# A change to a kernel

A Trainium2 kernel in raw Bass. Each change is traced through the code before it is run; then its result is given, and at the end why.

## The inputs

From the reference program:

~~~python
kernel_name = 'mk_adaln_d1_jaxref_r4_3e8f2e'
~~~

The reference program's inputs, by name, type and shape:

~~~text
L0_attn_x: float32 [4, 512, 512]
L0_attn_Wxproj: float32 [257, 512]
L0_attn_Winproj: float32 [128, 512]
L0_attn_Woutproj: float32 [512, 128]
L0_attn_conv_w: float32 [512, 1, 4]
L0_attn_conv_b: float32 [512]
L0_attn_A_log: float32 [128]
L0_attn_D: float32 [512]
L0_ffn_w_router: float32 [2, 512]
L0_ffn_w_fc: float32 [2, 2048, 512]
L0_ffn_w_proj: float32 [2, 512, 2048]
L0_c: float32 [4, 512]
L0_wmod: float32 [512, 3072]
~~~

## The kernel

This version passes the check below. Parts that the changes do not touch are left out, as marked.

~~~python
import concourse.bass as bass
from concourse import mybir
import numpy as np
from contextlib import ExitStack
F32 = mybir.dt.float32
F32R = mybir.dt.float32r
I32 = mybir.dt.int32
U32 = mybir.dt.uint32
ALU = mybir.AluOpType
ACT = mybir.ActivationFunctionType
P = 128
NB = 4
L = 512
DM = 512
S = 128
TAPS = 4
PAD = TAPS - 1
HID = 2048
NE = 2
TOK = NB * L
KT = DM // P
TJ = L // P
TILE = 256
SUB = TILE // P
NT = TOK // TILE + 1
ROWS = NT * TILE
HB = 256
# ... lines 28 to 34 stand in the diff
    def __init__(self, eng, sem):
        self.eng, self.sem, self.n = eng, sem, 0
    def mark(self, ins):
        ins.then_inc(self.sem, 1)
        self.n += 1
        return self.n
    def settle(self):
        self.eng.wait_ge(self.sem, self.n)
    def link(self, ins):
        self.mark(ins)
        self.settle()
def wait(eng, sem, count):
    if isinstance(count, int) and count <= 0:
        return
    eng.wait_ge(sem, count)
def build(nc, x, cT, wmod, wx, win, wout, conv_w, conv_b, A_log, Dvec, w_router, wffn, out):
    with ExitStack() as ctx:
        base = (nc.sbuf_base + 63) // 64 * 64
        def at(name, shape, dt, offset):
            return nc.alloc_sbuf_tensor_at(name, shape, dt, offset=base + offset)
        def sem(name):
            return ctx.enter_context(nc.semaphore(name))
        def psum(name):
# ... lines 58 to 64 stand in the diff
        AB = HM * TILE * 4
        o_a = o_acc + NT * SUB * DM * 4
        o_const = o_a + 5 * AB
        raw = at("raw", [P, CH, 512], F32, o_raw)
        Whi = at("Whi", [P, 2, CH, 512], F32R, o_whi)
# ... lines 70 to 72 left out
        acc = at("acc", [P, NT * SUB, DM], F32, o_acc)
        sorted_rows = at("sorted_rows", [P, NT * SUB, DM], F32, o_acc)
        alo = at("alo", [P, HM, TILE], F32R, o_a)
        ahi = at("ahi", [P, HM, TILE], F32R, o_a + AB)
# ... lines 77 to 85 stand in the diff
        def take(name, shape, dt=F32):
            o = cur[0]
            cur[0] += (int(np.prod(shape[1:])) * 4 + 31) // 32 * 32
# ... lines 89 to 95 stand in the diff
        lw = take("lw", [P, L])
        delta = take("delta", [P, L])
        dA = take("dA", [P, L])
        o_wr = cur[0]
        Bu = take("Bu", [P, L])
        hs = take("hs", [P, L])
        hT = take("hT", [P, KT, L + PAD])
        o_xc = cur[0]
# ... lines 104 to 126 stand in the diff
            o = cur[0]
            cur[0] += (int(np.prod(shape[1:])) * 4 + 31) // 32 * 32
            assert cur[0] <= top, cur[0] - top
            return at(name, shape, dt, o)
        ident = const("ident", [P, P])
# ... lines 132 to 138 stand in the diff
        cw = const("cw", [P, KT, TAPS])
        cb = const("cb", [P, KT])
        Dv = const("Dv", [P, KT])
# ... lines 142 to 149 stand in the diff
        ve = const("ve", [P, TJ])
        r0 = const("r0", [P, TJ])
# ... lines 152 to 155 left out
        st2 = const("st2", [P, TJ, 6])
        mv2 = const("mv2", [P, TJ, 2])
        ve2 = const("ve2", [P, TJ])
        r02 = const("r02", [P, TJ])
        lnv2 = const("lnv2", [P, TJ])
        tt2 = const("tt2", [P, TJ])
# ... lines 162 to 194 stand in the diff
        s_wm = [sem(f"wmod_landed{i}") for i in range(6)]
        s_small = sem("small_landed")
        s_wt = sem("mixer_weights_landed")
        s_wr = sem("router_landed")
        s_gbc = sem("ga_broadcast_landed")
        s_bc = sem("mod_broadcast_landed")
        s_md = sem("mod_stored")
        s_x = [sem(f"x_landed{b}") for b in range(NB)]
        s_raw = [sem("raw_fc_landed"), sem("raw_proj_landed")]
        s_xs = [sem(f"sorted_landed{i}") for i in range(NT)]
# ... lines 205 to 210 stand in the diff
        s_dconst = sem("dve_consts")
        s_sil = sem("silu_exp_done")
        s_silu = sem("silu_ready")
        s_mc = sem("mod_columns_done")
        s_cols = sem("mod_columns_ready")
# ... lines 216 to 225 stand in the diff
        s_l0 = sem("mixer_ln_step")
        s_r0 = sem("mixer_rstd_guess")
# ... lines 228 to 245 left out
        s_x2 = sem("x2_ready")
        s_ve2 = sem("expert_stats_ready")
# ... lines 248 to 251 left out
        s_lg = sem("margin_products_ready")
        s_h2m = sem("h2_scaled")
        s_h2 = sem("h2_ready_pool")
        s_h2d = sem("h2_ready_dve")
# ... lines 256 to 262 stand in the diff
        s_pos = sem("positions_ready")
        s_tid = sem("token_numbers_ready")
# ... lines 265 to 277 left out
        s_yy = [sem(f"y_done{s}") for s in range(SUB)]
        s_au = [sem("a_used0"), s_yy[SUB - 1]]
        s_yu = [sem(f"y_used{s}") for s in range(SUB)]
        s_fin = sem("final_steps")
        s_or = [sem(f"out_row_ready{s}") for s in range(SUB)]
        EARLY = {0: (0, 1, 2), 1: (3, 4, 5), 2: (6, 7)}
        DVE_H2 = (2, 3)
# ... lines 285 to 288 left out
        def _(sp):
            def load_wmod(n, row):
                sp.dma_start(wm[n][:, :, :], wmod[row]).then_inc(s_wm[n], 16)
            sp.dma_start(c_sb[:, :], cT).then_inc(s_c, 16)
            sp.dma_start(x_in[:, 0], x[0]).then_inc(s_x[0], 16)
            load_wmod(0, 1)
            load_wmod(1, 0)
            for dst, src in ((cw[:, :, :], conv_w), (cb[:, :], conv_b), (Dv[:, :], Dvec), (Al[:, :], A_log)):
                sp.dma_start(dst, src).then_inc(s_small, 16)
# ... lines 298 to 320 stand in the diff
                sp.wait_ge(s_x2, TJ * (b - 1))
                sp.dma_start(x_in[:, b % 2], x[b]).then_inc(s_x[b], 16)
            for i in range(2):
                sp.wait_ge(s_whi, 4 * i + 4)
                sp.wait_ge(s_wlo, 4 * i + 4)
                sp.dma_start(raw[:, 4 * i:4 * i + 4], wffn[1, :, 4 * i:4 * i + 4]).then_inc(s_raw[i], 16)
            sp.wait_ge(s_sc1, 16 * (NB * TJ + SUB))
            sp.wait_ge(s_x2, TJ * NB)
            for t in range(NT):
                sp.dma_start(sorted_rows[:, SUB * t:SUB * t + SUB],
                             rows_dram[TILE * t:TILE * t + TILE].rearrange("(s p) d -> p s d", p=P)).then_inc(s_xs[t], 16)
            with sp.Fori(2, NHB) as hb:
                for i in range(2):
                    sp.wait_ge(s_whi, CH * (hb - 1) + 4 * i + 4)
                    sp.wait_ge(s_wlo, CH * (hb - 1) + 4 * i + 4)
                    sp.dma_start(raw[:, 4 * i:4 * i + 4], wffn[hb, :, 4 * i:4 * i + 4]).then_inc(s_raw[i], 16)
# ... lines 337 to 393 stand in the diff
                    pool.wait_ge(s_n0, 2)
# ... lines 395 to 405 stand in the diff
                pool.indirect_dma_start(out=res_dram, out_offset=bass.IndirectOffsetOnAxis(ap=gapI[:, g:g + 1], axis=0),
                                        in_=gap[:, :], in_offset=None).then_inc(s_sc2, 16)
            pool.wait_ge(s_sc1, 16 * (NB * TJ + SUB))
# ... lines 409 to 421 stand in the diff
        def _(act):
            def guess1(b):
# ... lines 424 to 427 left out
            def normalize1(b):
                act.wait_ge(s_rs, b + 1)
                wait(act, s_zT, KT * b)
                for j in range(TJ):
                    act.activation(z[:, j, :], x_in[:, b % 2, j, :], ACT.Identity, bias=nm[:, j:j + 1],
                                   scale=rs[:, j:j + 1]).then_inc(s_z, 1)
            def modulate1(b):
                wait(act, s_cv, KT * b)
                wait(act, s_pb, 2 * b)
                for k in range(KT):
                    act.wait_ge(s_zT, KT * b + k + 1)
                    act.activation(hT[:, k, PAD:PAD + L], pT[k % 2][:, :], ACT.Identity,
                                   bias=cols[:, 0, k, b:b + 1], scale=cols[:, 1, k, b:b + 1]).then_inc(s_hT, 1)
# ... lines 441 to 458 left out
            def guess2(b):
                act.wait_ge(s_ve2, b + 1)
                act.activation(lnv2[:, :], ve2[:, :], ACT.Ln).then_inc(s_l2, 1)
                act.wait_ge(s_l2, b + 1)
                act.activation(r02[:, :], lnv2[:, :], ACT.Exp, scale=-0.5).then_inc(s_r2, 1)
            def normalize2(b):
# ... lines 465 to 480 stand in the diff
            act.wait_ge(s_c, 16)
            act.activation(sc[:, :], c_sb[:, :], ACT.Exp, scale=-1.0).then_inc(s_sil, 1)
            guess1(0)
# ... lines 484 to 490 stand in the diff
            log_part(0)
            act.wait_ge(s_An, 1)
# ... lines 493 to 499 stand in the diff
                    exp_minus_abs(b + 1)
                    log_part(b + 1)
# ... lines 502 to 507 left out
                if b + 2 < NB:
                    guess1(b + 2)
# ... lines 510 to 518 stand in the diff
            def high_rows(t):
                for s in range(SUB * t, SUB * t + SUB):
# ... lines 521 to 523 left out
            def job(hb, t):
                i = NT * hb + t
                for m in range(HM):
                    act.wait_ge(s_h[m], i + 1)
                    wait(act, s_q[m], i)
                    act.activation(relu_h[:, m, :], hP[m][:, 0:TILE], ACT.Relu).then_inc(s_relu[m], 1)
                for m in range(HM):
                    act.wait_ge(s_q[m], i + 1)
                    wait(act, s_au[m], i)
                    act.activation(ahi[:, m, :], twice_h[:, m, :], ACT.Square, scale=0.5).then_inc(s_ah[m], 1)
                    wait(act, s_al2[m], i)
                    act.activation(a_full[:, m, :], twice_h[:, m, :], ACT.Square, scale=0.5).then_inc(s_af[m], 1)
            high_rows(0)
# ... lines 537 to 545 stand in the diff
            with act.Fori(1, NHB - 1) as hb:
                job(hb, 0)
                act.wait_ge(s_yy[SUB - 1], NT * hb)
                for i in range(2):
                    with act.Fori(4 * i, 4 * i + 4) as c:
                        job(hb, c + 1)
                        act.wait_ge(s_raw[i], 16 * (hb + 2))
                        split(hb + 1, c)
            with act.Fori(0, NT) as t:
# ... lines 555 to 578 stand in the diff
                    for j in range(TJ):
                        if k == 0:
                            pe.wait_ge(s_z, TJ * b + j + 1)
                        mm = pe.transpose(pT[k % 2][:, P * j:P * j + P], z[:, j, P * k:P * k + P], ident[:, :])
                    mm.then_inc(s_zT, 1)
            def products(b):
                wait(pe, s_dl, b)
                for k in range(KT):
                    pe.wait_ge(s_hT, KT * b + k + 1)
                    mm = pe.matmul(pD[:, :], wdb[:, k, :], hT[:, k, PAD:PAD + L], start=(k == 0), stop=(k == KT - 1))
                mm.then_inc(s_pd, 1)
                wait(pe, s_hm, b)
                for n, bk in enumerate((pB, pC)):
                    for k in range(KT):
                        mm = pe.matmul(bk[:, :], wx_sb[:, k, S * n:S * n + S], hT[:, k, PAD:PAD + L],
# ... lines 594 to 600 left out
            def mixer_output(b):
# ... lines 602 to 604 left out
                for j in range(TJ):
# ... lines 606 to 611 left out
                    for m in range(KT):
                        mm = pe.matmul(pR[j % 2][:, P * m:P * m + P], xc[:, b % 2, m, tokens], diag[:, b, m, :],
                                       start=False, stop=(m == KT - 1))
                    mm.then_inc(s_y, 1)
            def prefix(b):
                pe.wait_ge(s_m1, b + 1)
                pe.wait_ge(s_x2, TJ * (b + 1))
# ... lines 619 to 637 stand in the diff
                mixer_output(b)
# ... lines 639 to 642 left out
            def transpose_rows(t):
                for s in range(SUB * t, SUB * t + SUB):
# ... lines 645 to 647 left out
                    for k in range(KT):
                        mm = pe.transpose(xP[s % 2][:, P * k:P * k + P], sorted_rows[:, s, P * k:P * k + P], ident[:, :])
                    mm.then_inc(s_xt, 1)
            PARTS = ((0, 0), (0, 1), (1, 0))
            W, XS, A = (Whi, Wlo), (XShi, XSlo), (ahi, alo)
# ... lines 653 to 730 left out
        def _(dve):
            own = Steps(dve, s_dve)
            def stats(rows, stt, mvt, vet, done):
                for j in range(TJ):
                    own.mark(dve.bn_stats(stt[:, j, :], rows(j)))
                own.settle()
                dve.sem_inc(s_pass, 1)
                for j in range(TJ):
                    own.mark(dve.bn_aggr(mvt[:, j, :], stt[:, j, :]))
                own.settle()
                dve.tensor_scalar(vet[:, :], mvt[:, :, 1], EPS, None, ALU.add).then_inc(done, 1)
# ... lines 742 to 756 left out
            def conv(b, tap, ks, done):
                for k in ks:
                    if tap == 0:
                        dve.wait_ge(s_y0, KT * b + k + 1)
                    else:
                        dve.wait_ge(s_dve, done[k])
                    ins = dve.scalar_tensor_tensor(xc[:, b % 2, k, :], hT[:, k, tap:tap + L],
                                                   cw[:, k, tap:tap + 1], xc[:, b % 2, k, :], ALU.mult, ALU.add)
                    if tap < PAD - 1:
                        done[k] = own.mark(ins)
                    else:
                        ins.then_inc(s_cv, 1)
# ... lines 769 to 774 left out
            def softplus(b):
                dve.wait_ge(s_lw, b + 1)
                own.link(dve.tensor_tensor(lw[:, :], lw[:, :], u[:, :], ALU.subtract))
                wait(dve, s_dA, b)
                dve.scalar_tensor_tensor(delta[:, :], pD[:, :], 0.0, lw[:, :], ALU.max, ALU.add).then_inc(s_dl, 1)
            def scan(b):
# ... lines 781 to 787 left out
                wait(dve, s_y, TJ * b)
                own.link(dve.tensor_tensor_scan(hs[:, :], dA[:, :], Bu[:, :], 0.0, ALU.mult, ALU.add))
                dve.wait_ge(s_pb, 2 * b + 2)
# ... lines 791 to 819 stand in the diff
                dve.wait_ge(s_m1, b + 1)
                own.link(dve.tensor_tensor(pos[:, :], m1[:, :], back[:, TJ * b:TJ * b + TJ], ALU.mult))
                own.link(dve.tensor_tensor(pos[:, :], pos[:, :], tokF[:, TJ * b:TJ * b + TJ], ALU.add))
# ... lines 823 to 826 left out
                dve.tensor_tensor(rank[:, :], rank[:, :], pR[0][:, 0:TJ], ALU.add).then_inc(s_rk, 1)
                dve.wait_ge(s_rk, b + 1)
                wait(dve, s_sc1, 16 * TJ * b)
                wait(dve, s_sc2, 16 * TJ * b)
# ... lines 831 to 859 stand in the diff
            dve.wait_ge(s_sil, 1)
# ... lines 861 to 870 stand in the diff
                if k < KT - 1:
# ... lines 872 to 902 stand in the diff
                wait(dve, s_sc2, 16 * TJ * b)
                taps = {}
# ... lines 905 to 914 left out
                if nxt:
                    conv(b + 1, 1, (2, 3), taps)
                    conv(b + 1, 2, range(KT), taps)
                stats2(b)
                if nxt:
# ... lines 920 to 944 stand in the diff
                    dve.wait_ge(s_xhi, s + 1)
                    dve.tensor_tensor(XSlo[:, :, P * s:P * s + P], xP[s % 2][:, :].rearrange("p (k t) -> p k t", k=KT),
                                      XShi[:, :, P * s:P * s + P].bitcast(F32), ALU.subtract).then_inc(s_xlo, 1)
            def twice(hb, t):
                i = NT * hb + t
                for m in range(HM):
                    dve.wait_ge(s_relu[m], i + 1)
                    wait(dve, s_af[m], i)
                    dve.tensor_tensor(twice_h[:, m, :], relu_h[:, m, :], hP[m][:, 0:TILE], ALU.add).then_inc(s_q[m], 1)
            def low(hb, t):
                i = NT * hb + t
                for m in range(HM):
                    dve.wait_ge(s_af[m], i + 1)
                    wait(dve, s_au[m], i)
                    dve.tensor_tensor(alo[:, m, :], a_full[:, m, :], ahi[:, m, :].bitcast(F32),
                                      ALU.subtract).then_inc(s_al2[m], 1)
            def accumulate(mode, hb, t):
                i = NT * hb + t
                for s in range(SUB):
                    dve.wait_ge(s_yy[s], i + 1)
                    sub = acc[:, bass.ds(SUB * t + s, 1), :].rearrange("p o d -> p (o d)")
                    if mode == "first":
                        dve.tensor_copy(sub, yP[s][:, :]).then_inc(s_yu[s], 1)
                    elif mode == "add":
                        dve.tensor_tensor(sub, sub, yP[s][:, :], ALU.add).then_inc(s_yu[s], 1)
                    else:
# ... lines 971 to 986 stand in the diff
                    low_rows(t + 1)
# ... lines 988 to 995 stand in the diff
                with dve.Fori(1, NT) as t:
                    twice(hb, t)
# ... lines 998 to 1007 stand in the diff
            accumulate("last", NHB - 1, NT - 1)
def kernel(**inputs):
# ... lines 1010 to 1012 left out
    def rows(m):
# ... lines 1014 to 1037 left out
~~~

## The check

Each version is built for the chip and then run in the instruction-level simulator with its race detector on. The run must end, and the outputs must be finite and agree with the reference within bounds. A version can fail by a data race, a semaphore race, a deadlock, NaN or inf, wrong values, a read of memory that it has not written, or a refusal by the build. The simulator fills memory that was never written with NaN and refuses most reads of bytes that still belong to an earlier tile.

## Change 1, to the kernel above

~~~diff
--- before.py
+++ after.py
@@ -28,7 +28,8 @@
 NHB = HID // HB
 HM = HB // P
 CH = 8
-ROW = 2 * DM + 8
+ROW = DM + 8
+MODW = 3 * DM + 8
 EPS = 1e-5
 NO_TOKEN = 2 * TOK - 1
 class Steps:
@@ -58,7 +59,7 @@
             return ctx.enter_context(nc.psum_tensor(name, [P, 512], F32))
         CHB = CH * 512 * 4
         o_raw, o_whi = 0, CHB
-        o_wlo = o_whi + CHB + TJ * ROW * 4
+        o_wlo = o_whi + CHB + 2 * TJ * ROW * 4
         o_xs = o_wlo + 2 * CHB
         XSB = KT * ROWS * 4
         o_acc = o_xs + 2 * XSB
@@ -77,9 +78,9 @@
         relu_h = at("relu_h", [P, HM, TILE], F32, o_a + 2 * AB)
         twice_h = at("twice_h", [P, HM, TILE], F32, o_a + 3 * AB)
         a_full = at("a_full", [P, HM, TILE], F32, o_a + 4 * AB)
-        res_row = [at(f"res_row{s}", [P, ROW], F32, o_raw + s * ROW * 4) for s in range(SUB)]
-        out_row = [at(f"out_row{s}", [P, DM], F32, o_raw + SUB * ROW * 4 + s * DM * 4) for s in range(SUB)]
-        res = at("res", [P, TJ, ROW], F32, o_whi + CHB)
+        res_row = [[at(f"res_row{o}_{s}", [P, ROW], F32, o_raw + (SUB * o + s) * ROW * 4) for s in range(SUB)] for o in range(2)]
+        gb_row = [[at(f"gb_row{o}_{s}", [P, DM], F32, o_whi + (SUB * o + s) * DM * 4) for s in range(SUB)] for o in range(2)]
+        res = at("res", [P, 2, TJ, ROW], F32, o_whi + CHB)
         z = at("z", [P, TJ, DM], F32, o_wlo + CHB)
         h2 = at("h2", [P, TJ, DM], F32, o_wlo + CHB + TJ * DM * 4)
         cur = [o_xs]
@@ -89,7 +90,7 @@
             assert cur[0] <= o_const, cur[0] - o_const
             return at(name, shape, dt, o)
         o_bc = cur[0]
-        bc = take("bc", [P, NB, 3, DM])
+        bc = take("bc", [P, NB, MODW])
         x_in = take("x_in", [P, 2, TJ, DM])
         u = take("u", [P, L])
         w1 = take("w1", [P, L])
@@ -104,23 +105,17 @@
         xc = take("xc", [P, 2, KT, L])
         diag = take("diag", [P, NB, KT, P])
         woutg = take("woutg", [P, NB, DM])
-        margin_w = take("margin_w", [P, NB, DM])
         wx_sb = take("wx_sb", [P, KT, 2 * S + 1])
         wdb = take("wdb", [P, KT, P])
         win_sb = take("win_sb", [P, KT, S])
         wout_sb = take("wout_sb", [P, DM])
-        gap = at("gap", [P, ROW], F32, o_a)
-        assert cur[0] <= o_a + 5 * AB
-        gap_over = cur[0] > o_a
-        if gap_over:
-            gap = take("gap2", [P, ROW])
+        junk = take("junk", [P, DM])
         slots = [o_bc, o_bc + KT * 2048, o_bc + 2 * KT * 2048, o_whi + CHB, o_whi + CHB + KT * 2048, o_xc + KT * 2048]
         wm = [at(f"wm{n}", [P, KT, 512], F32, o) for n, o in enumerate(slots)]
         wr = at("wr", [P, NE, DM], F32, o_wr)
         ga_bc = at("ga_bc", [P, NB, DM], F32, o_wlo + CHB + TJ * DM * 4)
         modrow = at("modrow", [NB, 4, DM], F32, o_raw)
-        row_sg = at("row_sg", [NB, DM], F32, o_raw + 4 * DM * 4)
-        row_ab = at("row_ab", [NB, DM], F32, o_raw + 5 * DM * 4)
+        packed = at("packed", [NB, MODW], F32, o_raw + 4 * DM * 4)
         cur = [o_const]
         top = 229368 - base
         def const(name, shape, dt=F32):
@@ -132,7 +127,7 @@
         before = const("before", [P, P])
         ones = const("ones", [P, P])
         wdiff = const("wdiff", [P, DM])
-        junk = const("junk", [P, DM])
+        gap = const("gap", [P, ROW])
         c_sb = const("c_sb", [P, KT * NB])
         sc = const("sc", [P, KT * NB])
         sct = const("sct", [P, KT * NB])
@@ -142,8 +137,6 @@
         Al = const("Al", [P, 1])
         Acol = const("Acol", [P, 1])
         cols = const("cols", [P, 3, KT, NB])
-        csg = const("csg", [P, KT * NB])
-        cab = const("cab", [P, KT * NB])
         Dga = const("Dga", [P, KT, NB])
         st = const("st", [P, TJ, 6])
         mv = const("mv", [P, TJ, 2])
@@ -162,33 +155,32 @@
         rs2 = const("rs2", [P, TJ])
         nm2 = const("nm2", [P, TJ])
         lg = const("lg", [P, TJ])
-        shift = const("shift", [P, NB])
         m1 = const("m1", [P, TJ])
         al = const("al", [P, TJ])
         eal = const("eal", [P, TJ])
-        topw = const("topw", [P, TJ])
+        den = const("den", [P, TJ])
         incl = const("incl", [P, TJ])
         rank = const("rank", [P, TJ])
         pos = const("pos", [P, TJ])
         run = const("run", [P, 1])
         posI = const("posI", [P, TJ], I32)
-        tokI = const("tokI", [P, NB * TJ], I32)
+        tokbat = const("tokbat", [P, NB * TJ, 2], I32)
         tokF = const("tokF", [P, NB * TJ])
         back = const("back", [P, NB * TJ])
         n0f = const("n0f", [P, 1])
         n0I = const("n0I", [P, 1], I32)
         gapf = const("gapf", [P, SUB])
         gapI = const("gapI", [P, SUB], I32)
-        idx_out = const("idx_out", [P, SUB], I32)
         bank = [psum(f"bank{i}") for i in range(8)]
         pT = bank[0:2]
         pB, pC, pD, pX = bank[2:6]
         pR = bank[6:8]
-        col_bank = [pX, pR[0], pR[1]]
         hP = bank[0:2]
         yP = bank[2:4]
         xP = bank[4:6]
-        mod_dram = nc.dram_tensor("mod_rows", [NB, 4 * DM], F32, kind="Internal").ap()
+        ga_dram = nc.dram_tensor("ga_rows", [NB, DM], F32, kind="Internal").ap()
+        gb_dram = nc.dram_tensor("gb_rows", [NB, DM], F32, kind="Internal").ap()
+        mod_dram = nc.dram_tensor("mod_rows", [NB, MODW], F32, kind="Internal").ap()
         rows_dram = nc.dram_tensor("sorted_tokens", [ROWS, DM], F32, kind="Internal").ap()
         res_dram = nc.dram_tensor("sorted_residuals", [ROWS, ROW], F32, kind="Internal").ap()
         s_c = sem("c_landed")
@@ -205,6 +197,7 @@
         s_rr = [sem(f"res_row_landed{i}") for i in range(SUB)]
         s_sc1 = sem("tokens_scattered")
         s_sc2 = sem("residuals_scattered")
+        s_gr = [sem(f"gb_row_landed{i}") for i in range(SUB)]
         s_out = [sem(f"out_scattered{i}") for i in range(SUB)]
         s_pass = sem("waits_passed")
         s_const = sem("pool_consts")
@@ -216,10 +209,10 @@
         s_mm = sem("mod_row_done")
         s_mr = sem("mod_row_ready")
         s_wdb = sem("delta_weights_ready")
+        s_Dga = sem("D_ga_ready")
         s_diag = sem("diagonals_ready")
         s_wd = sem("router_difference_ready")
         s_wg = sem("out_weights_ready")
-        s_mw = sem("margin_weights_ready")
         s_A = sem("A_exp_done")
         s_An = sem("A_ready")
         s_zz = sem("mixer_stats_ready")
@@ -256,7 +249,7 @@
         s_al = sem("margin_ready")
         s_ea = sem("margin_exp_ready")
         s_tw = sem("top_weight_ready")
-        s_gb = sem("gates_ready")
+        s_pad = sem("residual_padding_ready")
         s_m1 = sem("expert_mask_ready")
         s_pf = sem("prefix_counts_done")
         s_rk = sem("ranks_ready")
@@ -298,23 +291,23 @@
             for dst, src in ((wx_sb[:, :, :], wx), (win_sb[:, :, :], win), (wout_sb[:, :], wout)):
                 sp.dma_start(dst, src).then_inc(s_wt, 16)
             load_wmod(2, 2)
-            sp.dma_start(x_in[:, 1], x[1]).then_inc(s_x[1], 16)
             sp.dma_start(wr[:, :, :].rearrange("p e d -> p (e d)"),
                          w_router.rearrange("e d -> (e d)").partition_broadcast(P)).then_inc(s_wr, 16)
             load_wmod(3, 4)
+            sp.dma_start(x_in[:, 1], x[1]).then_inc(s_x[1], 16)
             load_wmod(4, 3)
             load_wmod(5, 5)
-            sp.wait_ge(s_mr, 1)
-            sp.dma_start(mod_dram[:, 0:DM], modrow[:, 0, :]).then_inc(s_md, 16)
+            sp.wait_ge(s_mr, 3)
+            sp.dma_start(ga_dram, modrow[:, 2, :]).then_inc(s_md, 16)
             sp.wait_ge(s_md, 16)
             for b in range(NB):
-                sp.dma_start(ga_bc[:, b, :], mod_dram[b, 0:DM].partition_broadcast(P)).then_inc(s_gbc, 16)
-            sp.wait_ge(s_mr, 4)
-            sp.dma_start(mod_dram[:, DM:4 * DM], modrow[:, 1:4, :].rearrange("b c d -> b (c d)")).then_inc(s_md, 16)
-            sp.wait_ge(s_md, 32)
+                sp.dma_start(ga_bc[:, b, :], ga_dram[b].partition_broadcast(P)).then_inc(s_gbc, 16)
+            sp.wait_ge(s_mr, 6)
+            sp.dma_start(mod_dram, packed[:, :]).then_inc(s_md, 16)
+            sp.dma_start(gb_dram, modrow[:, 3, :]).then_inc(s_md, 16)
+            sp.wait_ge(s_md, 48)
             for b in range(NB):
-                sp.dma_start(bc[:, b, :, :].rearrange("p c d -> p (c d)"),
-                             mod_dram[b, DM:4 * DM].partition_broadcast(P)).then_inc(s_bc, 16)
+                sp.dma_start(bc[:, b, :], mod_dram[b].partition_broadcast(P)).then_inc(s_bc, 16)
             for i in range(2):
                 sp.dma_start(raw[:, 4 * i:4 * i + 4], wffn[0][:, 4 * i:4 * i + 4]).then_inc(s_raw[i], 16)
             for b in range(2, NB):
@@ -337,57 +330,50 @@
             sp.wait_ge(s_whi, CH * NHB)
             sp.wait_ge(s_wlo, CH * NHB)
             sp.wait_ge(s_sc2, 16 * (NB * TJ + SUB))
-            def load_residual(t, s):
-                sp.dma_start(res_row[s][:, :], res_dram[bass.ds(TILE * t + P * s, P), :]).then_inc(s_rr[s], 16)
-            for s in range(SUB):
-                load_residual(0, s)
-            with sp.Fori(1, NT) as t:
+            for t in range(NT):
                 for s in range(SUB):
-                    sp.wait_ge(s_or[s], t)
-                    load_residual(t, s)
+                    wait(sp, s_out[s], 16 * (t - 1))
+                    sp.dma_start(res_row[t % 2][s][:, :], res_dram[TILE * t + P * s:TILE * t + P * s + P, :]).then_inc(s_rr[s], 16)
         @block.gpsimd
         def _(pool):
             pool.memset(ident[:, :], 0.0).then_inc(s_const, 1)
             pool.memset(before[:, :], 1.0).then_inc(s_const, 1)
-            pool.iota(tokI[:, :], pattern=[[P, NB * TJ]], base=0, channel_multiplier=1).then_inc(s_const, 1)
+            pool.iota(tokbat[:, :, 0], pattern=[[P, NB * TJ]], base=0, channel_multiplier=1).then_inc(s_const, 1)
+            pool.iota(tokbat[:, :, 1], pattern=[[1, NB], [0, TJ]], base=0, channel_multiplier=0).then_inc(s_const, 1)
             pool.memset(gap[:, :], 0.0).then_inc(s_const, 1)
-            pool.wait_ge(s_const, 4)
+            pool.wait_ge(s_const, 5)
             pool.affine_select(out=ident[:, :], in_=ident[:, :], compare_op=ALU.not_equal, fill=1.0, base=0,
                                pattern=[[-1, P]], channel_multiplier=1).then_inc(s_const, 1)
             pool.affine_select(out=before[:, :], in_=before[:, :], compare_op=ALU.is_gt, fill=0.0, base=0,
                                pattern=[[1, P]], channel_multiplier=-1).then_inc(s_const, 1)
-            pool.iota(gap[:, 2 * DM:2 * DM + 1].bitcast(I32), pattern=[[0, 1]], base=NO_TOKEN,
+            pool.iota(gap[:, DM + 1:DM + 2].bitcast(I32), pattern=[[0, 1]], base=NO_TOKEN,
                       channel_multiplier=0).then_inc(s_const, 1)
-            pool.wait_ge(s_const, 7)
+            pool.wait_ge(s_const, 8)
             pool.wait_ge(s_wt, 48)
             pool.wait_ge(s_gbc, 16 * NB)
             for b in range(NB):
                 pool.tensor_tensor(woutg[:, b, :], wout_sb[:, :], ga_bc[:, b, :], ALU.mult).then_inc(s_wg, 1)
-            pool.wait_ge(s_mr, 4)
-            pool.memset(res[:, :, 2 * DM:ROW], 0.0).then_inc(s_const, 1)
-            pool.wait_ge(s_const, 8)
-            pool.wait_ge(s_wd, 1)
+            pool.wait_ge(s_mr, 6)
+            pool.memset(res[:, :, :, DM:ROW], 0.0).then_inc(s_pad, 1)
+            pool.wait_ge(s_pad, 1)
             pool.wait_ge(s_bc, 16 * NB)
-            for b in range(NB):
-                pool.tensor_tensor(margin_w[:, b, :], bc[:, b, 0, :], wdiff[:, :], ALU.mult).then_inc(s_mw, 1)
             def low(hb, c):
                 pool.wait_ge(s_whi, CH * hb + c + 1)
                 pool.tensor_tensor(Wlo[:, hb % 2, c, :], raw[:, c, :], Whi[:, hb % 2, c, :].bitcast(F32),
                                    ALU.subtract).then_inc(s_wlo, 1)
             for b in range(NB):
-                wait(pool, s_sc2, 16 * TJ * b)
-                pool.tensor_copy(res[:, :, 2 * DM:2 * DM + 1].bitcast(I32),
-                                 tokI[:, TJ * b:TJ * b + TJ].rearrange("p (j o) -> p j o", o=1)).then_inc(s_tid, 1)
+                wait(pool, s_sc2, 16 * TJ * (b - 1))
+                pool.tensor_copy(res[:, b % 2, :, DM + 1:DM + 3].bitcast(I32), tokbat[:, TJ * b:TJ * b + TJ, :]).then_inc(s_tid, 1)
                 for n, j in enumerate(h2_by_pool(b)):
                     pool.wait_ge(s_lg, TJ * b + j + 1)
-                    pool.tensor_tensor(h2[:, j, :], h2[:, j, :], bc[:, b, 0, :], ALU.mult).then_inc(s_h2m, 1)
+                    pool.tensor_tensor(h2[:, j, :], h2[:, j, :], bc[:, b, 0:DM], ALU.mult).then_inc(s_h2m, 1)
                     pool.wait_ge(s_h2m, TJ * b + n + 1)
-                    pool.tensor_tensor(h2[:, j, :], h2[:, j, :], bc[:, b, 1, :], ALU.add).then_inc(s_h2, 1)
+                    pool.tensor_tensor(h2[:, j, :], h2[:, j, :], bc[:, b, DM:2 * DM], ALU.add).then_inc(s_h2, 1)
                 pool.wait_ge(s_pos, b + 1)
                 pool.wait_ge(s_h2, TJ * b + len(h2_by_pool(b)))
-                if b == NB - 1:
-                    pool.wait_ge(s_h2d, len(DVE_H2))
                 for j in range(TJ):
+                    if b == NB - 1 and j in DVE_H2:
+                        pool.wait_ge(s_h2d, DVE_H2.index(j) + 1)
                     pool.indirect_dma_start(out=rows_dram, out_offset=bass.IndirectOffsetOnAxis(ap=posI[:, j:j + 1], axis=0),
                                             in_=h2[:, j, :], in_offset=None).then_inc(s_sc1, 16)
                 if b == NB - 1:
@@ -395,11 +381,11 @@
                     for g in range(SUB):
                         pool.indirect_dma_start(out=rows_dram, out_offset=bass.IndirectOffsetOnAxis(ap=gapI[:, g:g + 1], axis=0),
                                                 in_=gap[:, 0:DM], in_offset=None).then_inc(s_sc1, 16)
-                pool.wait_ge(s_gb, TJ * (b + 1))
+                pool.wait_ge(s_tw, b + 1)
                 pool.wait_ge(s_tid, b + 1)
                 for j in range(TJ):
                     pool.indirect_dma_start(out=res_dram, out_offset=bass.IndirectOffsetOnAxis(ap=posI[:, j:j + 1], axis=0),
-                                            in_=res[:, j, :], in_offset=None).then_inc(s_sc2, 16)
+                                            in_=res[:, b % 2, j, :], in_offset=None).then_inc(s_sc2, 16)
                 for c in EARLY.get(b, ()):
                     low(0, c)
             for g in range(SUB):
@@ -409,13 +395,25 @@
             with pool.Fori(1, NHB) as hb:
                 with pool.Fori(0, CH) as c:
                     low(hb, c)
-            with pool.Fori(0, NT) as t:
+            def gather_gb(t):
+                for s in range(SUB):
+                    pool.wait_ge(s_rr[s], 16 * (t + 1))
+                    wait(pool, s_or[s], t - 1)
+                    pool.indirect_dma_start(out=gb_row[t % 2][s][:, :], out_offset=None, in_=gb_dram,
+                                            in_offset=bass.IndirectOffsetOnAxis(
+                                                ap=res_row[t % 2][s][:, DM + 2:DM + 3].bitcast(I32), axis=0)).then_inc(s_gr[s], 16)
+            pool.wait_ge(s_yy[SUB - 1], NT * (NHB - 1))
+            gather_gb(0)
+            gather_gb(1)
+            for t in range(NT):
                 for s in range(SUB):
                     pool.wait_ge(s_or[s], t + 1)
-                    pool.sem_inc(s_pass, 1)
-                    pool.indirect_dma_start(out=out, out_offset=bass.IndirectOffsetOnAxis(ap=idx_out[:, s:s + 1], axis=0),
-                                            in_=out_row[s][:, :], in_offset=None, bounds_check=TOK - 1,
+                    pool.indirect_dma_start(out=out, out_offset=bass.IndirectOffsetOnAxis(
+                                                ap=res_row[t % 2][s][:, DM + 1:DM + 2].bitcast(I32), axis=0),
+                                            in_=acc[:, SUB * t + s, :], in_offset=None, bounds_check=TOK - 1,
                                             oob_is_err=False).then_inc(s_out[s], 16)
+                if t + 2 < NT:
+                    gather_gb(t + 2)
             for s in range(SUB):
                 pool.wait_ge(s_out[s], 16 * NT)
         @block.scalar
@@ -465,16 +463,14 @@
                 act.wait_ge(s_rs2, b + 1)
                 wait(act, s_sc1, 16 * TJ * b)
                 for j in range(TJ):
-                    act.activation(h2[:, j, :], res[:, j, 0:DM], ACT.Identity, bias=nm2[:, j:j + 1],
+                    act.activation(h2[:, j, :], res[:, b % 2, j, 0:DM], ACT.Identity, bias=nm2[:, j:j + 1],
                                    scale=rs2[:, j:j + 1]).then_inc(s_z2, 1)
             def margin_exp(b):
                 act.wait_ge(s_al, b + 1)
                 act.activation(eal[:, :], al[:, :], ACT.Exp, scale=-1.0).then_inc(s_ea, 1)
-            def gates(b):
-                act.wait_ge(s_tw, b + 1)
-                for j in range(TJ):
-                    act.activation(res[:, j, DM:2 * DM], bc[:, b, 2, :], ACT.Identity,
-                                   scale=topw[:, j:j + 1]).then_inc(s_gb, 1)
+            def diagonals(b):
+                for k in range(KT):
+                    act.activation(diag[:, b, k, :], ident[:, :], ACT.Identity, scale=Dga[:, k, b:b + 1]).then_inc(s_diag, 1)
             def split(hb, c):
                 act.activation(Whi[:, hb % 2, c, :], raw[:, c, :], ACT.Copy).then_inc(s_whi, 1)
             act.preload_act_table_set("natural_log_exp_and_others")
@@ -484,7 +480,7 @@
             act.wait_ge(s_small, 64)
             act.activation(Acol[:, :], Al[:, :], ACT.Exp).then_inc(s_A, 1)
             normalize1(0)
-            act.wait_ge(s_cols, 2)
+            act.wait_ge(s_cols, 1)
             act.wait_ge(s_dconst, 1)
             modulate1(0)
             exp_minus_abs(0)
@@ -493,7 +489,10 @@
             decay(0)
             guess1(1)
             normalize1(1)
-            act.wait_ge(s_mr, 4)
+            act.wait_ge(s_const, 8)
+            act.wait_ge(s_Dga, KT)
+            diagonals(0)
+            act.wait_ge(s_mr, 6)
             for b in range(NB):
                 if b + 1 < NB:
                     modulate1(b + 1)
@@ -510,9 +509,8 @@
                 margin_exp(b)
                 if b + 2 < NB:
                     normalize1(b + 2)
-                if b == 0:
-                    act.wait_ge(s_bc, 16 * NB)
-                gates(b)
+                if b + 1 < NB:
+                    diagonals(b + 1)
                 for c in EARLY.get(b, ()):
                     act.wait_ge(s_raw[c // 4], 16)
                     split(0, c)
@@ -537,9 +535,9 @@
             for t in range(NT):
                 if t + 1 < NT:
                     high_rows(t + 1)
-                if t == 0:
+                job(0, t)
+                if t == 1:
                     act.wait_ge(s_sc2, 16 * (NB * TJ + SUB))
-                job(0, t)
                 if t > 0:
                     act.wait_ge(s_raw[(t - 1) // 4], 32)
                     split(1, t - 1)
@@ -555,24 +553,19 @@
                 job(NHB - 1, t)
         @block.tensor
         def _(pe):
-            def mod_columns(n):
-                pe.wait_ge(s_wm[n], 16)
-                for m in range(KT):
-                    o = NB * m
-                    for k in range(KT):
-                        mm = pe.matmul(col_bank[n][:, o:o + NB], wm[n][:, k, P * m:P * m + P], sc[:, NB * k:NB * k + NB],
-                                       start=(k == 0), stop=(k == KT - 1))
-                mm.then_inc(s_mc, 1)
-            def mod_rows(r, n):
-                if r < 2:
-                    pe.wait_ge(s_cols, r + 2)
-                else:
-                    pe.wait_ge(s_mr, r - 1)
-                pe.wait_ge(s_wm[n], 16)
+            def mod_row(r):
+                wait(pe, s_mr, r - 1)
+                pe.wait_ge(s_wm[r], 16)
                 for k in range(KT):
-                    mm = pe.matmul(pR[r % 2][0:NB, :], sc[:, NB * k:NB * k + NB], wm[n][:, k, :],
+                    mm = pe.matmul(pR[r % 2][0:NB, :], sc[:, NB * k:NB * k + NB], wm[r][:, k, :],
                                    start=(k == 0), stop=(k == KT - 1))
                 mm.then_inc(s_mm, 1)
+            def mod_columns(rows):
+                for n in rows:
+                    for k in range(KT):
+                        o = NB * (KT * n + k)
+                        mm = pe.transpose(pX[:, o:o + NB], modrow[0:NB, n, P * k:P * k + P], ident[0:NB, 0:NB])
+                mm.then_inc(s_mc, 1)
             def transposes1(b):
                 for k in range(KT):
                     wait(pe, s_hT, KT * b + k - 1)
@@ -619,19 +612,24 @@
                 pe.matmul(pR[0][:, 0:TJ], before[:, :], m1[:, :], start=True, stop=True).then_inc(s_pf, 1)
                 pe.matmul(pR[1][:, 0:TJ], ones[:, :], m1[:, :], start=True, stop=True).then_inc(s_pf, 1)
             pe.wait_ge(s_silu, 1)
-            mod_columns(0)
-            mod_columns(1)
-            pe.wait_ge(s_const, 7)
+            mod_row(0)
+            mod_row(1)
+            pe.wait_ge(s_const, 8)
+            pe.wait_ge(s_mr, 2)
+            mod_columns((0, 1))
+            mod_row(2)
             transposes1(0)
             pe.wait_ge(s_wdb, 1)
             products(0)
-            mod_columns(2)
-            mod_rows(0, 2)
+            pe.wait_ge(s_mr, 3)
             pe.wait_ge(s_cols, 1)
+            mod_columns((2,))
+            mod_row(3)
+            pe.wait_ge(s_cols, 2)
             state_product(0)
-            for r in range(1, 4):
-                mod_rows(r, r + 2)
-            pe.wait_ge(s_mr, 4)
+            mod_row(4)
+            mod_row(5)
+            pe.wait_ge(s_mr, 6)
             for b in range(NB):
                 if b + 1 < NB:
                     transposes1(b + 1)
@@ -791,29 +789,24 @@
                 dve.tensor_tensor(hs[:, :], hs[:, :], pC[:, :], ALU.mult).then_inc(s_hm, 1)
             def residual(b, j):
                 dve.wait_ge(s_y, TJ * b + j + 1)
-                dve.tensor_tensor(res[:, j, 0:DM], pR[j % 2][:, :], x_in[:, b % 2, j, :], ALU.add).then_inc(s_x2, 1)
+                dve.tensor_tensor(res[:, b % 2, j, 0:DM], pR[j % 2][:, :], x_in[:, b % 2, j, :], ALU.add).then_inc(s_x2, 1)
             def stats2(b):
                 dve.wait_ge(s_x2, TJ * (b + 1))
                 wait(dve, s_rs2, b)
-                stats(lambda j: res[:, j, 0:DM], st2, mv2, ve2, s_ve2)
+                stats(lambda j: res[:, b % 2, j, 0:DM], st2, mv2, ve2, s_ve2)
             def newton2(b):
                 dve.wait_ge(s_r2, b + 1)
                 dve.wait_ge(s_ve2, b + 1)
                 wait(dve, s_z2, TJ * b)
                 newton(ve2, r02, tt2, rs2, mv2, nm2, s_rs2)
             def margins(b):
-                if b == 0:
-                    dve.wait_ge(s_bc, 16 * NB)
-                    dve.wait_ge(s_mw, NB)
-                    for c in range(NB):
-                        own.link(dve.tensor_tensor_reduce(junk[:, :], bc[:, c, 1, :], wdiff[:, :], 1.0, 0.0, ALU.mult,
-                                                          ALU.add, shift[:, c:c + 1]))
+                dve.wait_ge(s_bc, 16 * NB)
                 for j in range(TJ):
                     dve.wait_ge(s_z2, TJ * b + j + 1)
-                    dve.tensor_tensor_reduce(junk[:, :], h2[:, j, :], margin_w[:, b, :], 1.0, 0.0, ALU.mult, ALU.add,
+                    dve.tensor_tensor_reduce(junk[:, :], h2[:, j, :], bc[:, b, 2 * DM:3 * DM], 1.0, 0.0, ALU.mult, ALU.add,
                                              lg[:, j:j + 1]).then_inc(s_lg, 1)
                     dve.wait_ge(s_lg, TJ * b + j + 1)
-                own.link(dve.tensor_scalar(lg[:, :], lg[:, :], shift[:, b:b + 1], None, ALU.add))
+                own.link(dve.tensor_scalar(lg[:, :], lg[:, :], bc[:, b, 3 * DM:3 * DM + 1], None, ALU.add))
                 dve.tensor_scalar(m1[:, :], lg[:, :], 0.0, None, ALU.is_gt).then_inc(s_m1, 1)
                 dve.scalar_tensor_tensor(al[:, :], lg[:, :], -1.0, lg[:, :], ALU.mult, ALU.max).then_inc(s_al, 1)
             def positions(b):
@@ -831,29 +824,23 @@
                 dve.tensor_tensor(posI[:, :], pos[:, :], rank[:, :], ALU.subtract).then_inc(s_pos, 1)
             def top_weight(b):
                 dve.wait_ge(s_ea, b + 1)
-                wait(dve, s_gb, TJ * b)
-                own.link(dve.tensor_scalar(topw[:, :], eal[:, :], 1.0, None, ALU.add))
-                dve.reciprocal(topw[:, :], topw[:, :]).then_inc(s_tw, 1)
+                own.link(dve.tensor_scalar(den[:, :], eal[:, :], 1.0, None, ALU.add))
+                dve.wait_ge(s_pad, 1)
+                dve.reciprocal(res[:, b % 2, :, DM:DM + 1], den[:, :].rearrange("p (j o) -> p j o", o=1)).then_inc(s_tw, 1)
             def clamp(g, sg, ab, signal):
                 own.link(dve.tensor_scalar(sg, g, 0.0, 2.0, ALU.is_ge, ALU.mult))
                 own.link(dve.scalar_tensor_tensor(ab, g, -1.0, g, ALU.mult, ALU.max))
                 own.link(dve.tensor_scalar(ab, ab, 0.25, None, ALU.max))
                 dve.scalar_tensor_tensor(g, sg, -1.0, ab, ALU.add, ALU.mult).then_inc(signal, 1)
-            def mod_column(col, n, one):
-                dve.wait_ge(s_mc, n + 1)
-                return dve.tensor_scalar(cols[:, col, :, :].rearrange("p k b -> p (k b)"),
-                                         col_bank[n][:, 0:KT * NB], one, None, ALU.add)
-            def mod_row(r, one, clamped):
+            def mod_row(r, dst, one):
                 dve.wait_ge(s_mm, r + 1)
-                ins = dve.tensor_scalar(modrow[0:NB, r, :], pR[r % 2][0:NB, :], one, None, ALU.add)
-                if clamped:
-                    own.link(ins)
-                    clamp(modrow[0:NB, r, :], row_sg[0:NB, :], row_ab[0:NB, :], s_mr)
-                else:
-                    ins.then_inc(s_mr, 1)
-            def diagonals(b):
-                for k in range(KT):
-                    dve.tensor_scalar(diag[:, b, k, :], ident[:, :], Dga[:, k, b:b + 1], None, ALU.mult).then_inc(s_diag, 1)
+                return dve.tensor_scalar(dst, pR[r % 2][0:NB, :], one, None, ALU.add)
+            def clamp_row(n):
+                clamp(modrow[0:NB, n, :], junk[0:NB, :], modrow[0:NB, 0, :], s_mr)
+            def columns(lo, hi, n):
+                dve.wait_ge(s_mc, n)
+                return dve.tensor_copy(cols[:, lo:hi, :, :].rearrange("p n k b -> p (n k b)"),
+                                       pX[:, KT * NB * lo:KT * NB * hi])
             own.mark(dve.memset(ones[:, :], 1.0))
             own.mark(dve.memset(run[:, :], 0.0))
             dve.memset(hT[:, :, 0:PAD], 0.0).then_inc(s_dconst, 1)
@@ -861,10 +848,11 @@
             own.link(dve.tensor_scalar(sct[:, :], sc[:, :], 1.0, None, ALU.add))
             own.link(dve.reciprocal(sct[:, :], sct[:, :]))
             dve.tensor_tensor(sc[:, :], c_sb[:, :], sct[:, :], ALU.mult).then_inc(s_silu, 1)
+            dve.memset(packed[:, 3 * DM:MODW], 0.0).then_inc(s_dconst, 1)
             stats1(0)
             newton1(0)
-            mod_column(1, 0, 1.0).then_inc(s_cols, 1)
-            mod_column(0, 1, 0.0).then_inc(s_cols, 1)
+            mod_row(0, modrow[0:NB, 1, :], 1.0).then_inc(s_mr, 1)
+            mod_row(1, modrow[0:NB, 0, :], 0.0).then_inc(s_mr, 1)
             dve.wait_ge(s_wt, 48)
             for k in range(KT):
                 ins = dve.tensor_scalar(wdb[:, k, :], ones[:, :], wx_sb[:, k, 2 * S:2 * S + 1], None, ALU.mult)
@@ -872,31 +860,36 @@
                     own.mark(ins)
                 else:
                     ins.then_inc(s_wdb, 1)
+            columns(0, 2, 1).then_inc(s_cols, 1)
+            own.link(mod_row(2, modrow[0:NB, 2, :], 0.0))
+            clamp_row(2)
             dve.wait_ge(s_A, 1)
             dve.tensor_scalar(Acol[:, :], Acol[:, :], -1.0, None, ALU.mult).then_inc(s_An, 1)
             taps = {}
-            for tap in range(PAD):
-                conv(0, tap, range(KT), taps)
-            own.link(mod_column(2, 2, 0.0))
-            clamp(cols[:, 2, :, :].rearrange("p k b -> p (k b)"), csg[:, :], cab[:, :], s_cols)
+            conv(0, 0, range(KT), taps)
             softplus_residue(0)
-            dve.wait_ge(s_cols, 3)
+            conv(0, 1, range(KT), taps)
+            softplus(0)
+            conv(0, 2, range(KT), taps)
+            columns(2, 3, 2).then_inc(s_cols, 1)
+            dve.wait_ge(s_cols, 2)
             for k in range(KT):
-                own.mark(dve.tensor_scalar(Dga[:, k, :], cols[:, 2, k, :], Dv[:, k:k + 1], None, ALU.mult))
-            softplus(0)
-            mod_row(0, 0.0, True)
-            dve.wait_ge(s_const, 7)
-            diagonals(0)
+                dve.tensor_scalar(Dga[:, k, :], cols[:, 2, k, :], Dv[:, k:k + 1], None, ALU.mult).then_inc(s_Dga, 1)
             dve.wait_ge(s_wr, 16)
-            dve.tensor_tensor(wdiff[:, :], wr[:, 1, :], wr[:, 0, :], ALU.subtract).then_inc(s_wd, 1)
+            own.link(dve.tensor_tensor(wdiff[:, :], wr[:, 1, :], wr[:, 0, :], ALU.subtract))
+            dve.wait_ge(s_dconst, 2)
+            own.link(mod_row(3, packed[0:NB, 0:DM], 1.0))
+            dve.tensor_tensor(packed[0:NB, 2 * DM:3 * DM], packed[0:NB, 0:DM], wdiff[0:NB, :], ALU.mult).then_inc(s_mr, 1)
             stats1(1)
             newton1(1)
-            mod_row(1, 1.0, False)
-            mod_row(2, 0.0, False)
-            mod_row(3, 0.0, True)
-            own.link(dve.tensor_copy(tokF[:, :], tokI[:, :]))
+            own.link(mod_row(4, packed[0:NB, DM:2 * DM], 0.0))
+            dve.tensor_tensor_reduce(junk[0:NB, :], packed[0:NB, DM:2 * DM], wdiff[0:NB, :], 1.0, 0.0, ALU.mult,
+                                     ALU.add, packed[0:NB, 3 * DM:3 * DM + 1]).then_inc(s_mr, 1)
+            dve.wait_ge(s_mr, 5)
+            own.link(mod_row(5, modrow[0:NB, 3, :], 0.0))
+            clamp_row(3)
+            own.link(dve.tensor_copy(tokF[:, :], tokbat[:, :, 0]))
             own.link(dve.tensor_scalar(back[:, :], tokF[:, :], -1.0, float(ROWS - 1), ALU.mult, ALU.add))
-            dve.wait_ge(s_wd, 1)
             for b in range(NB):
                 nxt = b + 1 < NB
                 scan(b)
@@ -920,25 +913,21 @@
                     softplus_residue(b + 1)
                     softplus(b + 1)
                 newton2(b)
-                if b == 0:
-                    for c in range(1, NB):
-                        diagonals(c)
                 if b + 2 < NB:
                     stats1(b + 2)
                 margins(b)
                 if b + 2 < NB:
                     newton1(b + 2)
-                if b == NB - 1:
-                    for n, j in enumerate(DVE_H2):
-                        dve.wait_ge(s_lg, TJ * b + j + 1)
-                        own.link(dve.tensor_tensor(h2[:, j, :], h2[:, j, :], bc[:, b, 0, :], ALU.mult))
-                        dve.tensor_tensor(h2[:, j, :], h2[:, j, :], bc[:, b, 1, :], ALU.add).then_inc(s_h2d, 1)
                 positions(b)
                 if b == NB - 1:
                     own.link(dve.tensor_scalar(n0f[:, :], run[:, :], -1.0, float(TOK), ALU.mult, ALU.add))
                     dve.tensor_copy(n0I[:, :], n0f[:, :]).then_inc(s_n0, 1)
                     own.link(dve.tensor_scalar(gapf[:, :], tokF[:, 0:SUB], n0f[:, 0:1], None, ALU.add))
                     dve.tensor_copy(gapI[:, :], gapf[:, :]).then_inc(s_n0, 1)
+                    for j in DVE_H2:
+                        dve.wait_ge(s_lg, TJ * b + j + 1)
+                        own.link(dve.tensor_tensor(h2[:, j, :], h2[:, j, :], bc[:, b, 0:DM], ALU.mult))
+                        dve.tensor_tensor(h2[:, j, :], h2[:, j, :], bc[:, b, DM:2 * DM], ALU.add).then_inc(s_h2d, 1)
                 top_weight(b)
             def low_rows(t):
                 for s in range(SUB * t, SUB * t + SUB):
@@ -971,16 +960,16 @@
                         dve.tensor_tensor(sub, sub, yP[s][:, :], ALU.add).then_inc(s_yu[s], 1)
                         dve.wait_ge(s_yu[s], i + 1)
                         dve.wait_ge(s_rr[s], 16 * (t + 1))
-                        wait(dve, s_out[s], 16 * t)
-                        dve.tensor_tensor(sub, sub, res_row[s][:, DM:2 * DM], ALU.mult).then_inc(s_fin, 1)
-                        dve.tensor_copy(idx_out[:, s:s + 1], res_row[s][:, 2 * DM:2 * DM + 1].bitcast(I32)).then_inc(s_fin, 1)
-                        dve.wait_ge(s_fin, 2 * (SUB * t + s + 1))
-                        dve.tensor_tensor(out_row[s][:, :], sub, res_row[s][:, 0:DM], ALU.add).then_inc(s_or[s], 1)
+                        dve.wait_ge(s_gr[s], 16 * (t + 1))
+                        row = res_row[t % 2][s]
+                        dve.scalar_tensor_tensor(sub, sub, row[:, DM:DM + 1], gb_row[t % 2][s][:, :], ALU.mult,
+                                                 ALU.mult).then_inc(s_fin, 1)
+                        dve.wait_ge(s_fin, SUB * t + s + 1)
+                        dve.tensor_tensor(sub, sub, row[:, 0:DM], ALU.add).then_inc(s_or[s], 1)
             def finish_block(mode, hb):
                 twice(hb, 0)
                 accumulate(mode, hb - 1, NT - 1)
                 low(hb, 0)
-            dve.wait_ge(s_gb, NB * TJ)
             low_rows(0)
             for t in range(NT):
                 if t + 1 < NT:
@@ -988,8 +977,6 @@
                 twice(0, t)
                 if t > 0:
                     accumulate("first", 0, t - 1)
-                if t == 0:
-                    dve.wait_ge(s_sc2, 16 * (NB * TJ + SUB))
                 low(0, t)
             finish_block("first", 1)
             with dve.Fori(1, NHB - 1) as hb:
@@ -998,10 +985,7 @@
                     accumulate("add", hb, t - 1)
                     low(hb, t)
                 finish_block("add", hb + 1)
-            twice(NHB - 1, 1)
-            accumulate("last", NHB - 1, 0)
-            low(NHB - 1, 1)
-            with dve.Fori(2, NT) as t:
+            for t in range(1, NT):
                 twice(NHB - 1, t)
                 accumulate("last", NHB - 1, t - 1)
                 low(NHB - 1, t)
~~~

### Trace

1. The hunks in order.
 - Constants: `ROW` 1032 to 520, new `MODW` 1544.
 - Layout: `o_wlo` moves; `res` gets two parities; `res_row` is 2x2; new `gb_row` at `o_whi`; `out_row` goes.
 - `bc` is [P,NB,MODW]; `margin_w` goes; `junk` moves to `take`, `gap` to `const`; `packed` aliases `o_raw`.
 - Small constants: `den`, `tokbat`; `csg`, `cab`, `shift`, `idx_out` go.
 - DRAM: `ga_dram`, `gb_dram`, `mod_dram`. Semaphores: `s_gr`, `s_Dga`, `s_pad` in; `s_mw`, `s_gb` out.
 - SP: new thresholds on `s_mr` and `s_md`; final residual loads by parity.
 - Pool: token/batch iota, padding, margin, `gather_gb`, scatter from `acc`.
 - Act: `diagonals`, no `gates`. PE: `mod_row`, transposing `mod_columns`.
 - DVE: `clamp_row`, `columns`, new startup order, new final accumulate.

2. Space. ROW=520, so `res` needs 2*4*520*4=16640 bytes; the gap before `o_wlo` is CHB+2*TJ*ROW*4 = 16384+16640, measured from `o_whi`. `Whi` is [P,2,CH,512] = 32768 bytes from `o_whi`. Formerly CHB+TJ*1032*4 = 16384+16512 = 32896; now 33024. Hence `res` shares Whi's second half, as before, and growth is 128 bytes. Wm slots 3 and 4 take 16384 bytes from `o_whi`+16384, ending 128 bytes short of or past the res region: slot 3 is KT*2048=8192 and slot 4 another 8192, ending at 32768. Fits. The const area changes: junk 2048 out, gap 2080 in; csg, cab -128; shift, idx_out out; tokbat +64. Small net change. Take area: `bc` 4*1544*4=24704 against 24576; margin_w -8192; junk +2048. Shrinks.

3. Slots 0..2 lie in `o_bc`, 3*8192=24576, within 24704. `bc` loads wait `s_md` 48, which follows `s_mr` 6, hence all rows' matmuls read wm0..2. Slot 5 is `o_xc`+8192, that is xc[1] (KT*L*4=8192). xc[1] is written for b=1 only after `act.wait_ge(s_mr, 6)`, hence after row 5 (DVE waits for `s_mm` 6 before it raises `s_mr` to 6). Closed.

4. `wr` lies at `o_wr` over Bu and hs: 2*512*4=4096 bytes, exactly. Bu is written in `scan(0)` after `wdiff` in DVE order with a link. Closed. `ga_bc` is over `h2`; h2 is written by act `normalize2(0)`, after `act.wait_ge(s_mr, 6)`; the Pool reads of ga_bc signal `s_wg`, which mixer_output consumes (left out) before s_y, residual, s_x2, stats2 and rs2. That chain covers only `ga_bc[:, 0]`; Act's wait for `s_wg` at NB before `normalize2(0)` (left out) closes the rest.

5. `modrow` and `packed` at `o_raw`: modrow [NB,4,512] takes 8192 bytes, packed 6176, total 14368 under 16384. raw loads wait `s_bc`? SP issues raw[0..] after `s_md` 48, so both source stores have landed. PE transposes read modrow rows 0..2; `columns(2,3,2)` precedes row 3's DVE write and `s_mr` 6. Closed.

6. `s_mr` counts: row 0 ->1, row 1 ->2, clamp_row(2)->3, row 3 ->4, row 4 ->5, clamp_row(3)->6. PE mod_row(r) waits r-1: row 2 needs 1, bank pR[0] freed. Row 3 needs 2, pR[1]. Row 4 needs 3, row 5 needs 4. Row 3's DVE read of pR[1] precedes its s_mr increment by link. Good. `clamp_row(2)` writes modrow[0] as scratch: read by PE transposes of rows 0 and 1; DVE precedes with `columns(0,2,1)` which waits s_mc 1, the last transpose. Closed. modrow[0] in clamp_row(3): after that. The SP store of `modrow[:,2]` waits s_mr 3. Multiple increments all come from DVE. Is the SP wait 3 unambiguous? One engine, in order.

7. PE startup against DVE for deadlock. PE: row0, row1, s_const 8, s_mr 2, transposes, row2, transposes1(0), wdb, products(0), s_mr 3, cols 1, columns((2,)), row 3, cols 2, state_product. DVE: stats1, newton1, row0, row1, wdb, columns(0,2,1), row2, clamp, s_A, conv tap 0 (s_y0, presumably Pool or Act after hT; the conv start is in left-out lines), softplus, columns(2,3,2), Dga, row 3. Act: guess1, s_small, normalize1, cols 1, s_dconst 1, modulate1, exp_minus_abs, log_part, An, decay, guess1(1), which needs DVE stats1(1), normalize1(1) needs newton1(1), then diagonals. DVE stats1(1) comes after row 3, which needs PE row 3 after columns 2; all available. x_in[1] load on SP: after load_wmod(3), which has no printed wait. SP wait s_mr 3 sits later. s_wt wait by Pool for woutg, then s_gbc: SP loads ga_bc after s_mr 3. Pool's `s_const` 8 precedes. Does `s_y0` come from Pool? Pool prints no such work, so Act's left-out `modulate1` neighbours supply it.

8. Is pX free for the transposes? pX holds columns at 0..32 from (0,1) and 32..48 from row 2. `state_product` uses pX after s_cols 2. Does a transpose's `first_mm` matter? Fp32 bits only; nothing accumulates. Row 2's transposes while DVE reads 0..32: PE waits s_cols 1. Closed. Transpose operand modrow[0:4, 128] with identity [4,4]: out [128,4]. Legal. cols layout (n k b) = 4*(4n+k)+b matches. cols[0]=row1 wmod? load_wmod(0,1) is scale, row 0 into modrow[1]; wm1 is shift into modrow[0]. modulate1 uses bias cols[0], scale cols[1]. Correct.

9. `s_dconst`: hT memset gives 1, packed memset 2; Act waits 1, same engine DVE. In-order completions on DVE hold by strict FIFO. The packed memset covers 3*DM..1544, written later by tensor_tensor_reduce column 3*DM, after wait 2. Good. Was wm data or another tile in raw earlier? No.

10. mod row 3 is wm3 = wffn row 4, scale (+1.0); row 4 is wmod 3, shift; row 5 is gate. packed[2DM..] = scale*wdiff, `wdiff[0:NB]` same partitions. Shift dot into 3*DM. Margins: sum(normalized*scale*wdiff)+shift. `junk[0:NB]` scratch in clamp_row is linked; the reduce's junk write comes next to clamp_row(3), which waits s_mr 5. Closed. In margins(0), junk is overwritten after clamp's final read, signalled by s_mr 6; DVE itself waits only s_mr 5. Reader `scalar_tensor_tensor(g, sg...)` then many linked ops: `own.link` tokF waits s_dve only, on later instructions of the same FIFO queue, which complete later. Closed.

11. Diagonals on Act: Dga on s_Dga KT, ident on s_const 8, per batch; mixer_output presumably waits s_diag. diag(b+1) is issued in iteration b before being needed in iteration b+1, but PE's order: products(b+1), then mixer_output(b+1) in iteration b+1. Act supplies diag KT*(b+2) at the end of iteration b. No cycle. The old s_diag count matches KT*(b+1).

12. res parity. Act/DVE write res[b%2] for b=2 after scatter b=0: residual's visible wait is `wait(dve, s_sc2, 16*TJ*b)` in the main loop, stronger than needed. Is it now a deadlock? It sat unchanged as context, at loop start after scan(b), waiting scatters of b-1. Pool does scatters after s_tw of b-1. Fine. Pool's `tensor_copy` writes DM+1..DM+2 after s_sc2 16*TJ*(b-1): b=2 awaits batch 0's four. Intermediate counts: batch 1's DMA increments in flight? Pool issues batch 1 scatters at the end of trip 1; at b=2 the wait is 64, and batch 1's four may be in flight, so partial increments of batch 1 can fill the count while one of batch 0 is unfinished. But DVE waited s_sc2 64 in its trip 1 before residuals, hence before s_pos/s_tw of b=1, before Pool issued batch 1. So 64 was reached before those were issued. Closed; at b=3, 128 likewise through DVE trip 2.

13. top_weight writes res[...,DM] (4 strided), after s_pad and positions. `den` reuse is same-engine: the reciprocal reads den, and DVE waits on its own later steps (`own.link`) before the next trip writes it. Scatter waits s_tw, s_tid, and res x2 via s_pos chain. Padding memset waits s_mr 6, so wm3/wm4 are read. Does the first residual write clash? Distinct columns. Earlier x2 vs PE row reads: after s_mr 6. Batch 1 parity at b=1 needs wm4: done.

14. `tokbat` copied as two I32 columns: int copy values <2^24. gap index DM+1 = NO_TOKEN 4095, DM+2 = 0 batch, valid. bounds_check 2047 drops pads. Gap topw 0.

15. Final. gb_row at `o_whi`, 8192 bytes = Whi[:,0] chunks 0..3. NHB=8; last hb=7 uses Whi[:,1]. Pool waits s_yy[1] ≥ NT*7: hb 6's last job complete; Whi[0] free. NT=9. res_row at raw: SP waits s_whi, s_wlo full. gather t waits s_rr[s] 16(t+1) and `s_or[s]` t-1: gb_row[t%2] used by t-2, freed at s_or t-1. SP load t waits s_out[s] 16*(t-1): scatter t-2 done reading its index. s_rr in-flight sharing: loads t=0 and t=1 share s_rr[s] with no wait between: SP's `wait` with 16*(t-1)=0 passes at t=1. Then `pool.wait_ge(s_rr[s], 16)` can be met by increments of load 0's engines and load 1's engines mixed. The Trainium skill, in the DMA page, states exactly this: two DMAs in flight sharing one semaphore can pass the wait early. Would the checker flag it? In passing code, `s_wm`, x, each has own sem; s_small/s_wt are shared but waited only at their total. s_raw[i] waits in between. s_sc2 waits at totals. The old residual load waited s_or between. s_md: 16 then, after that wait, two more to 48 total. s_x2 is compute. So this is a new pattern.

16. Is it closed elsewhere? For t=1 to be issued, SP needs nothing of load 0. Load t=2 waits s_out 16, fine, but load 1 may still be unread; s_rr 32 for load 1 is then shared with load 2 if load 1 is unfinished; gather_gb(1) waited s_rr 32 on Pool before scatter 0, so closed there. Likewise s_gr: gather_gb(0) and gather_gb(1) each increment s_gr[s]; gather_gb(1) waits s_rr 32 and s_or t-1=0, so both gathers are in flight on one s_gr[s], while DVE waits s_gr 16. Same shape again, on Pool's queue. s_out[s]: scatter t+1 can be issued while scatter t is in flight, and SP waits 16*(t-1), so also ambiguous.

17. For s_out the old code had DVE wait s_out 16*t before s_or t+1, which serialised scatters; that wait was removed. Now scatter t=1 follows s_or 2 without s_out 16, and SP's load 2 waits s_out[s] 16 while scatters 0 and 1 both may be counting. Three places, none closed by a printed line.

18. The forecast: startup and data values trace clean. Loads 0 and 1 on one `s_rr[s]` with a wait at 16 stand unordered on every schedule, so the detector is likely to report a wait different increments can meet. A simulator that counts DMAs on one queue in order would pass it; the Trainium skill says completion is not FIFO per engine. The forecast is a semaphore race.

Verdict before the run: it fails with a semaphore race (chance of passing: 30 in 100).

### Result

The version failed with a semaphore race.

~~~text
SemaphoreRace: Pool (I-543) waits for semaphore $128 res_row_landed0 >= 16, which can be met by SP (I-238) (incremented it to 16) and also by SP (I-240) (incremented it to 32): on hardware the wait may pass after either.
~~~

## Trying a fix

Step 15 found it: Pool I-543 is `gather_gb(0)` waiting `s_rr[0]` at 16, and SP I-238 and I-240 are loads 0 and 1. Steps 16 and 17 name the same slip on `s_gr` and `s_out`. Each in-flight parity needs its own semaphore.

~~~diff
--- before.py
+++ after.py
@@ -195,9 +195,9 @@
         s_raw = [sem("raw_fc_landed"), sem("raw_proj_landed")]
         s_xs = [sem(f"sorted_landed{i}") for i in range(NT)]
-        s_rr = [sem(f"res_row_landed{i}") for i in range(SUB)]
+        s_rr = [[sem(f"res_row_landed{o}_{i}") for i in range(SUB)] for o in range(2)]
         s_sc1 = sem("tokens_scattered")
         s_sc2 = sem("residuals_scattered")
-        s_gr = [sem(f"gb_row_landed{i}") for i in range(SUB)]
-        s_out = [sem(f"out_scattered{i}") for i in range(SUB)]
+        s_gr = [[sem(f"gb_row_landed{o}_{i}") for i in range(SUB)] for o in range(2)]
+        s_out = [[sem(f"out_scattered{o}_{i}") for i in range(SUB)] for o in range(2)]
         s_pass = sem("waits_passed")
         s_const = sem("pool_consts")
@@ -333,6 +333,6 @@
             for t in range(NT):
                 for s in range(SUB):
-                    wait(sp, s_out[s], 16 * (t - 1))
-                    sp.dma_start(res_row[t % 2][s][:, :], res_dram[TILE * t + P * s:TILE * t + P * s + P, :]).then_inc(s_rr[s], 16)
+                    wait(sp, s_out[t % 2][s], 16 * (t // 2))
+                    sp.dma_start(res_row[t % 2][s][:, :], res_dram[TILE * t + P * s:TILE * t + P * s + P, :]).then_inc(s_rr[t % 2][s], 16)
         @block.gpsimd
         def _(pool):
@@ -398,9 +398,9 @@
             def gather_gb(t):
                 for s in range(SUB):
-                    pool.wait_ge(s_rr[s], 16 * (t + 1))
+                    pool.wait_ge(s_rr[t % 2][s], 16 * (t // 2 + 1))
                     wait(pool, s_or[s], t - 1)
                     pool.indirect_dma_start(out=gb_row[t % 2][s][:, :], out_offset=None, in_=gb_dram,
                                             in_offset=bass.IndirectOffsetOnAxis(
-                                                ap=res_row[t % 2][s][:, DM + 2:DM + 3].bitcast(I32), axis=0)).then_inc(s_gr[s], 16)
+                                                ap=res_row[t % 2][s][:, DM + 2:DM + 3].bitcast(I32), axis=0)).then_inc(s_gr[t % 2][s], 16)
             pool.wait_ge(s_yy[SUB - 1], NT * (NHB - 1))
             gather_gb(0)
@@ -412,9 +412,10 @@
                                                 ap=res_row[t % 2][s][:, DM + 1:DM + 2].bitcast(I32), axis=0),
                                             in_=acc[:, SUB * t + s, :], in_offset=None, bounds_check=TOK - 1,
-                                            oob_is_err=False).then_inc(s_out[s], 16)
+                                            oob_is_err=False).then_inc(s_out[t % 2][s], 16)
                 if t + 2 < NT:
                     gather_gb(t + 2)
             for s in range(SUB):
-                pool.wait_ge(s_out[s], 16 * NT)
+                for o in range(2):
+                    pool.wait_ge(s_out[o][s], 16 * ((NT + 1 - o) // 2))
         @block.scalar
         def _(act):
@@ -960,6 +961,6 @@
                         dve.tensor_tensor(sub, sub, yP[s][:, :], ALU.add).then_inc(s_yu[s], 1)
                         dve.wait_ge(s_yu[s], i + 1)
-                        dve.wait_ge(s_rr[s], 16 * (t + 1))
-                        dve.wait_ge(s_gr[s], 16 * (t + 1))
+                        dve.wait_ge(s_rr[t % 2][s], 16 * (t // 2 + 1))
+                        dve.wait_ge(s_gr[t % 2][s], 16 * (t // 2 + 1))
                         row = res_row[t % 2][s]
                         dve.scalar_tensor_tensor(sub, sub, row[:, DM:DM + 1], gb_row[t % 2][s][:, :], ALU.mult,
~~~

Load t+2 follows scatter t, which follows the Pool and DVE waits for load t; gather t+2 follows `s_or` at t+1, and scatter t+2 follows SP's wait for scatter t. So no later increment on a parity can meet an earlier wait. The final counts are 80 and 64 for nine tiles. Six more semaphores are needed, probably within the 256 on the core, of which some are reserved. A later fault hidden until now, in values or in the last scatters, remains the main risk. Chance of passing: 83 in 100.

The patched version passed the check.

The run confirms that one semaphore per parity removes the reported race; the patched version was not run on a chip. No run tested the `s_gr` hunk alone. The cause's "the same slip on `s_gr` and `s_out`" is false for `s_out`: up to t = 6, `gather_gb(t + 2)` already stood between scatters t and t+1, and no wait below the total counts scatter 7 or 8. That split is unneeded and adds no order. The patch cures the fault and gives up no overlap.

## Why change 1 failed

The deciding rule is in the message and the Trainium skill's DMA page: two DMAs in flight on one semaphore can fill its count before the first has landed. The old code had `sp.wait_ge(s_or[s], t)` before load t. By then DVE had waited on and read load t-1, so only one load per semaphore was in flight. A chip could therefore gather with a stale index (not run).

The trace in hindsight. The forecast before the first run was right; step 15 decided it. Step 16's "scatter t+1 can be issued while scatter t is in flight" (as ambiguity for SP) and step 17's "Three places, none closed" are false. Pool issues `gather_gb(t + 2)` before scatter t+1. It waits for load t+2, which in the failing version waits for `s_out` at 16*(t+1). Only scatters 7 and 8 may overlap there, under the final total of 144. Two places were open, `s_rr` and `s_gr`. Step 2's "ending 128 bytes short of or past" is false: `wm4` ends at 32768 from `o_whi`, `res` at 33024, 256 further on. Step 10's "wffn row 4" is false: `load_wmod` reads `wmod[4]`. Step 12's "Act/DVE write res[b%2]" is false of Act: the diff removes `gates`, and the printed Act code only reads `res`. Steps 4, 7 and 11 rested partly on left-out lines.

To carry over. When a change double-buffers DMA loads and relaxes the wait between them, evaluate the first trips' thresholds: a wait that counts only the first of two loads on one semaphore is safe only when the second load's increment is ordered after that wait or after the first load's increments. Then follow the other queue's program order before calling each shared semaphore open.
